# A change to a kernel

A Trainium2 kernel in raw Bass. Each change is traced through the code before it is run; then its result is given, and at the end why.

## The inputs

From the reference program:

~~~python
kernel_name = 'mk_gnn_resnorm_d4_gnn_r32_0ce99b'
~~~

The reference program's inputs, by name, type and shape:

~~~text
x: float32 [3125, 128]
src: int32 [50000]
dst: int32 [50000]
edge_attr_128: float32 [50000, 128]
edge_attr_4: float32 [50000, 4]
edge_attr_8: float32 [50000, 8]
edge_type_32: int32 [50000]
node_type_16: int32 [3125]
L0_gnn_Wk: float32 [2, 16, 128, 128]
L0_gnn_Wq: float32 [2, 16, 128, 128]
L0_gnn_Wv: float32 [2, 16, 128, 128]
L0_gnn_Wa: float32 [2, 16, 128, 128]
L0_gnn_Watt: float32 [2, 8, 32, 16, 16]
L0_gnn_Wmsg: float32 [2, 8, 32, 16, 16]
L0_gnn_pri: float32 [2, 8, 32]
L0_gnn_skip: float32 [2, 16]
L0_gnn_ln_g: float32 [2, 128]
L0_gnn_ln_b: float32 [2, 128]
L0_gnn_ff_w: float32 [128, 128]
L0_gnn_ff_b: float32 [128]
L1_gnn_We: float32 [128, 128]
L1_gnn_be: float32 [128]
L1_gnn_W1: float32 [256, 128]
L1_gnn_b1: float32 [128]
L1_gnn_W2: float32 [128, 128]
L1_gnn_b2: float32 [128]
L2_gnn_W_up_s: float32 [32, 32]
L2_gnn_W_up_v: float32 [32, 32]
L2_gnn_A1: float32 [8, 64]
L2_gnn_b1: float32 [64]
L2_gnn_A2: float32 [64, 64]
L2_gnn_b2: float32 [64]
L2_gnn_A3: float32 [64, 128]
L2_gnn_W_out_s: float32 [64, 32]
L2_gnn_W_out_v: float32 [64, 32]
L3_gnn_W1: float32 [128, 128]
L3_gnn_b1: float32 [128]
L3_gnn_g1: float32 [128]
L3_gnn_bt1: float32 [128]
L3_gnn_W2: float32 [128, 128]
L3_gnn_b2: float32 [128]
L3_gnn_g2: float32 [128]
L3_gnn_bt2: float32 [128]
~~~

## The kernel

This version passes the check below. Parts that the changes do not touch are left out, as marked.

~~~python
# ... lines 1 to 7 stand in the diff
P = 128
N, E = 3125, 50000
NT = -(-N // P)
NP = NT * P
W = 512
# ... lines 13 to 16 left out
NC = NP // CH
TILES = EP // P
STREAMS, BLOCK, SEEK = 56, 8, 8
TURNS, BLOCKS = TILES // STREAMS, STREAMS // BLOCK
EARLY_TURNS = 13
SEEKS = (range(13, 30), range(30, TILES // SEEK))
COUNTS = {"qkv0": range(0, 24), "tab0": range(24, 152), "att0": range(152, 176), "upd0": range(176, 196),
          "qkv1": range(196, 220), "tab1": range(220, 348), "att1": range(348, 372), "upd1": range(372, TILES)}
EXT = N + 1
# ... lines 26 to 31 stand in the diff
PIECES = 16
FIRST_WIPES = 12
EARLY_WIPES = 21
# ... lines 35 to 38 left out
CHUNK = 4
# ... lines 40 to 45 left out
    def sb(self, name, shape, dt=F32):
        return self.stack.enter_context(self.nc.sbuf_tensor(f"{self.tag}_{name}", shape, dt))
    def ps(self, name, shape=(P, W)):
        return self.stack.enter_context(self.nc.psum_tensor(f"{self.tag}_{name}", list(shape), F32))
    def sem(self, name):
        s = self.nc.alloc_semaphore(f"{self.tag}_{name}")
        self.sems.append(s)
        return s
# ... lines 54 to 77 left out
def at(q, k, d):
    return q + (k + d) // 4, (k + d) % 4
def linked(eng, sem):
    return linked_from(eng, sem, 0)
def linked_from(eng, sem, begins):
    done = [begins]
    def link(ins):
        done[0] += 1
        ins.then_inc(sem, 1)
        eng.wait_ge(sem, done[0])
    return link
def constants(nc, K):
    with Stage(nc, "cst") as s:
# ... lines 91 to 93 left out
        head, tile, part = s.sb("head", [P, P], I32), s.sb("tile", [P, HS], I32), s.sb("part", [P, 1], I32)
        headf, tilef = s.sb("headf", [P, P]), s.sb("tilef", [P, HS])
        low, high = s.sb("low", [P, 1], I32), s.sb("high", [P, 1], I32)
# ... lines 97 to 99 left out
        def _(pool):
# ... lines 101 to 115 left out
            link(nc.gpsimd.iota(part[:, :], pattern=[[0, 1]], base=0, channel_multiplier=1))
# ... lines 117 to 120 left out
        def _(dve):
            dve.wait_ge(made, 15)
            done = [15]
            def link(ins):
# ... lines 125 to 130 stand in the diff
            link(nc.vector.tensor_scalar(high[:, :], part[:, :], 3, None, ALU.arith_shift_right))
            link(nc.vector.tensor_copy(lowf[:, :], low[:, :]))
            link(nc.vector.tensor_copy(highf[:, :], high[:, :]))
# ... lines 134 to 137 left out
def prepare(nc, K, D, hx, w):
    C = EP // P
    with Stage(nc, "idx") as s:
        searchable, typed, loaded, tiles_in, fetched, wiper, formed, opened, made = (
            s.sem(x) for x in ("searchable", "typed", "loaded", "tiles_in", "fetched", "wiper", "formed", "opened", "made"))
        marked, ranked, counted, celled, degreed, sought = (
            s.sem(x) for x in ("marked", "ranked", "counted", "celled", "degreed", "sought"))
# ... lines 145 to 147 left out
        based, placed_rows, kinded, alphaed, gated, numbered, blank, sent, filled, rows_in = (
            s.sem(x) for x in ("based", "placed_rows", "kinded", "alphaed", "gated", "numbered", "blank", "sent", "filled", "rows_in"))
# ... lines 150 to 153 left out
        bias = s.sb("bias", [P, C], BF16)
# ... lines 155 to 184 left out
        bank, shift, place, base, kind, alpha = (s.ps(x) for x in ("bank", "shift", "place", "base", "kind", "alpha"))
        S = search_space(s)
# ... lines 187 to 190 left out
        def _(sp):
            sp.wait_ge(wiper, 1)
            for i in range(2):
                part = slice(i * SLOTS // 2, (i + 1) * SLOTS // 2)
                sp.dma_start(slots_d[:, part, :], K.zero[:, 0:SLOTS // 2 * ROW].rearrange("p (t d) -> p t d", d=ROW)).then_inc(blank, 16)
# ... lines 196 to 200 left out
        def _(act):
# ... lines 202 to 218 left out
            act.dma_start(D.start_bias.rearrange("(p c) -> p c", p=P), bias[:, :]).then_inc(marks_out, 16)
# ... lines 220 to 223 left out
            nc.scalar.activation(K.rank_own[:, :, :].rearrange("p j g -> p (j g)"), bank[:, 0:TILES], ACT.Copy).then_inc(kept, 1)
# ... lines 225 to 227 left out
            for l in range(LAYERS):
                nc.scalar.activation(gates[:, l, :], gate[:, l:l + 1].broadcast_to([NTYPES, P]), ACT.Copy).then_inc(gated, 1)
            load_projection(nc, K, D, act, 0, w)
            act.wait_ge(degreed, 1)
            with nc.allow_non_contiguous_dma(reason="one number of each node"):
                act.dma_start(D.degree.rearrange("(t p) -> p t", p=P), K.degree[:, :]).then_inc(stored, 16)
# ... lines 234 to 238 left out
        def _(pool):
            nc.gpsimd.iota(node_i[:, :], pattern=[[P, NT]], base=0, channel_multiplier=1).then_inc(fetched, 1)
            nc.gpsimd.memset(K.zero[:, :], 0.0).then_inc(wiper, 1)
# ... lines 242 to 267 left out
        def _(pe):
# ... lines 269 to 286 left out
            pe.wait_ge(counted, 1)
# ... lines 288 to 293 left out
        def _(dve):
# ... lines 295 to 328 left out
            dve.wait_ge(numbered, 2)
# ... lines 330 to 364 left out
            dve.sem_inc(counted, 1)
# ... lines 366 to 384 left out
            for i in range(EARLY_TURNS):
                search(nc, K, dve, S, i, i)
            dve.wait_ge(filled, 16)
# ... lines 388 to 399 stand in the diff
        sp.dma_start(rows[:, i * WIPE:(i + 1) * WIPE], K.zero[:, 0:WIPE]).then_inc(K.cleared, 16)
def load_chunks(nc, K, D, sp):
    short, whole = (G - (CHUNKS - 1) * CHUNK) * J * HEADS, (CHUNKS - 1) * CHUNK * W
# ... lines 403 to 407 left out
def search_space(s):
    S = Names()
    S.sought, S.weighed, S.counted, S.placed = (s.sem(x) for x in ("s_sought", "s_weighed", "s_counted", "s_placed"))
    S.seek = [s.ps(f"seek{u}") for u in range(2)]
    S.equal = [s.sb(f"equal{u}", [P, P]) for u in range(2)]
    S.found, S.again, S.away = (s.sb(x, [P, SEEK]) for x in ("found", "again", "away"))
    return S
def lay_cells(nc, K, pe, S, i, turn):
    half = SEEK // 2
    for h in range(2):
        if i >= 1:
            pe.wait_ge(S.weighed, (2 * (i - 1) + h + 1) * half)
        for j in range(half):
            col = turn * SEEK + h * half + j
            last = nc.tensor.transpose(S.seek[h][:, j * P:(j + 1) * P], K.cell[:, col:col + 1].broadcast_to([P, P]), K.ident[:, :])
        last.then_inc(S.sought, 1)
def search(nc, K, dve, S, i, turn):
    half = SEEK // 2
    for k in range(SEEK):
        col = turn * SEEK + k
        if k % half == 0:
            dve.wait_ge(S.sought, 2 * i + k // half + 1)
        if k == 0 and i >= 1:
            dve.wait_ge(S.counted, 5 * i)
        if i * SEEK + k >= 2:
            dve.wait_ge(S.weighed, i * SEEK + k - 1)
        nc.vector.scalar_tensor_tensor(S.equal[k % 2][:, :], S.seek[k // half][:, k % half * P:(k % half + 1) * P],
                                       K.cell[:, col:col + 1], K.before[:, :], ALU.is_equal, ALU.mult,
# ... lines 436 to 442 stand in the diff
    nc.vector.tensor_tensor(S.away[:, :], K.spare[:, turn * SEEK % STREAMS:turn * SEEK % STREAMS + SEEK], K.cell[:, part], ALU.subtract).then_inc(S.counted, 1)
    dve.wait_ge(S.counted, 5 * i + 3)
    nc.vector.tensor_tensor(S.away[:, :], S.away[:, :], S.again[:, :], ALU.mult).then_inc(S.counted, 1)
    dve.wait_ge(S.counted, 5 * i + 4)
    nc.vector.tensor_tensor(S.away[:, :], S.away[:, :], K.cell[:, part], ALU.add).then_inc(S.counted, 1)
    dve.wait_ge(S.counted, 5 * i + 5)
    nc.vector.tensor_copy(K.place[:, part], S.away[:, :]).then_inc(S.placed, 1)
# ... lines 450 to 455 left out
def project(nc, K, D, l, hx, w, wk, wv, rows, outs, seeks, turns):
    M = 3 * P
    n, tiles, RO = SLOTS // J, -(-NT // J), 4
    with Stage(nc, f"qkv{l}") as s:
# ... lines 460 to 466 left out
        acc = [s.ps(f"acc{j}") for j in range(J)]
# ... lines 468 to 470 left out
        S = search_space(s)
# ... lines 472 to 492 left out
        def _(pool):
            nc.gpsimd.memset(wk[:, :, :], 0.0).then_inc(w_zeroed, 1)
            nc.gpsimd.memset(wv[:, :, :], 0.0).then_inc(w_zeroed, 1)
            if l == 0:
                pool.wait_ge(K.wiped, 16 * (3 * NT - 1))
# ... lines 498 to 540 left out
        def _(act):
            def turn_out(k):
# ... lines 543 to 545 left out
                nc.scalar.activation(turn[k % 2][:, :], flip[k % 2][:, :], ACT.Copy).then_inc(copied, 1)
# ... lines 547 to 572 left out
def update(nc, K, D, l, hx, store, next_w, turns):
# ... lines 574 to 576 left out
    with Stage(nc, f"upd{l}") as s:
# ... lines 578 to 580 left out
        less, mixed, counted, summed, rooted, over, shifted, normed, graded, stored = (
# ... lines 582 to 595 left out
        acc = [s.ps(f"acc{u}") for u in range(2)]
        STACK, R, FEATS = P // 16, 2, 4
# ... lines 598 to 614 left out
        def part(k):
# ... lines 616 to 701 left out
        def _(act):
# ... lines 703 to 727 left out
            def root(r):
                act.wait_ge(summed, HALF * (r + 1))
                nc.scalar.activation(sd[:, half(r)], mv[:, half(r), 1:2].rearrange("p j o -> p (j o)"), ACT.Sqrt,
                                     bias=K.eps[:, 0:1]).then_inc(rooted, 1)
# ... lines 732 to 824 left out
def first_rows(nc, K, D, tag, x, out):
    with Stage(nc, tag) as s:
# ... lines 827 to 830 left out
        h_turned, h_copied, mapped, added, counted, summed, rooted, over, normed = (
# ... lines 832 to 845 left out
        acc, res = ([s.ps(f"{x}{u}") for u in range(2)] for x in ("acc", "res"))
# ... lines 847 to 874 left out
        def _(pe):
# ... lines 876 to 896 left out
            def join(k):
# ... lines 898 to 910 left out
                for j in range(m):
                    at = slice(j * P, (j + 1) * P)
# ... lines 913 to 927 left out
        def _(act):
# ... lines 929 to 938 left out
            for k in range(n):
# ... lines 940 to 953 left out
                nc.scalar.activation(sd[u][:, 0:m], mv[u][:, 0:m, 1:2].rearrange("p j o -> p (j o)"), ACT.Sqrt,
                                     bias=K.eps[:, 0:1]).then_inc(rooted, 1)
# ... lines 956 to 1011 left out
def next_rows(nc, K, D, tag, x, cols=None, weight=None, through=None, rows=None, scale=None, dram=None, final=None):
    with Stage(nc, tag) as s:
        n = -(-NT // J)
        sums_in = [s.sem(f"sums_in{k}") for k in range(n)]
        loaded, mapped, split, held, added, counted, summed, rooted, over, normed = (
# ... lines 1017 to 1029 left out
        acc, res = ([s.ps(f"{x}{u}") for u in range(2)] for x in ("acc", "res"))
# ... lines 1031 to 1103 left out
        def _(act):
            def copy_x(k):
# ... lines 1106 to 1109 left out
                nc.scalar.activation(x_turn[u][:, 0:size], x_flip[u][:, 0:size], ACT.Copy).then_inc(x_copied, 1)
            for k in range(n + 1):
                if k >= 1 and through is not None:
                    copy_x(k - 1)
                if k < n:
# ... lines 1115 to 1118 left out
                    nc.scalar.activation(sd[u][:, 0:m], mv[u][:, 0:m, 1:2].rearrange("p j o -> p (j o)"), ACT.Sqrt,
                                         bias=K.eps[:, 0:1]).then_inc(rooted, 1)
# ... lines 1121 to 1126 left out
        def _(dve):
# ... lines 1128 to 1148 left out
            for k in range(n):
# ... lines 1150 to 1164 left out
                last.then_inc(counted, 1)
                dve.wait_ge(counted, k + 1)
# ... lines 1167 to 1174 left out
                nc.vector.reciprocal(rs[u][:, 0:m], sd[u][:, 0:m]).then_inc(over, 1)
# ... lines 1176 to 1178 left out
                if k >= 1 and through is not None:
                    keep(k - 1)
            if through is not None:
                keep(n - 1)
def adjacency(nc, K, D, tag, rows, out, spare, low_part, relu_bias=None, prepare=None, residual=None, residual_bias=None):
    R = 4
    with Stage(nc, tag) as s:
# ... lines 1186 to 1192 stand in the diff
        span_high, span_low, marks = s.sb("span_high", [STREAMS, P], F32R), s.sb("span_low", [STREAMS, P], F32R), s.sb("marks", [STREAMS, N + N % 2], F32R)
        topped, halved, spanned = s.sem("topped"), s.sem("halved"), s.sem("spanned")
        col = s.sb("col", [P, 1])
        n = -(-N // W)
        acc = [s.ps(f"acc{c}") for c in range(n)]
        ext = s.ps("ext")
        zeroed, weights_in, made = s.sem("zeroed"), s.sem("weights_in"), s.sem("made")
        up, *down = prepare or (None,)
        tmp = [s.sb(f"tmp{i}", [P, 32]) for i in range(2)]
        bias_in, biased, root_made, scale_made, scale_out = (
            s.sem(x) for x in ("bias_in", "biased", "root_made", "scale_made", "scale_out"))
        next_bias = s.sb("next_bias", [P, P])
        root = s.sb("root", [P, NT])
        out_scale = 1.0 / (10.0 * (2 * 32) ** 0.5)
        matrix = D.matrix[0:NP * AW, :].rearrange("(t p c) o -> t p (c o)", p=P, c=AW)
        block = s.block()
        def part(c):
            return slice(c * W, min(N, c * W + W))
# ... lines 1211 to 1224 stand in the diff
                if i == R - 1 and residual is not None:
                    sp.dma_start(next_bias[:, :], residual_bias.partition_broadcast(P)).then_inc(bias_in, 16)
                if i == R and prepare is not None:
                    sp.wait_ge(scale_made, 1)
                    with nc.allow_non_contiguous_dma(reason="one number of each node"):
                        sp.dma_start(D.scale.rearrange("(t p) -> p t", p=P), K.isd_rows[:, :]).then_inc(scale_out, 16)
                if i == R - 1 and prepare is not None:
# ... lines 1232 to 1240 left out
            if prepare is not None:
                sp.wait_ge(scale_out, 16)
        @block.gpsimd
        def _(pool):
            nc.gpsimd.iota(ids, pattern=[[1, N + N % 2]], base=0, channel_multiplier=0).then_inc(numbered, 1)
            nc.gpsimd.memset(out[:, N:NP], 0.0).then_inc(padded, 1)
            pool.wait_ge(padded, 1)
            if prepare is not None:
                for m in (up, *down, *tmp):
                    nc.gpsimd.memset(m[:, :], 0.0).then_inc(zeroed, 1)
        @block.tensor
# ... lines 1252 to 1264 stand in the diff
                    last.then_inc(ended, 1)
                for own in (high, low):
                    for c in range(n):
                        if i == NT - 1 and own is low and c == 0:
                            pe.wait_ge(taken, 1)
                            nc.tensor.transpose(ext[0:STREAMS, P:2 * P], ends[:, :], K.ident[:, :]).then_inc(tipped, 1)
                        last = add(i, c, own)
                last.then_inc(used, 1)
            pe.wait_ge(copied, 1)
            pe.wait_ge(hot, 1)
            for c in range(n):
                m = even(c).stop - even(c).start
                nc.tensor.matmul(acc[c][:, 0:m], span_high[:, :], marks[:, even(c)], start=False, stop=False)
# ... lines 1278 to 1292 stand in the diff
                dve.wait_ge(weights_in, 16 * 12)
                link = linked(dve, made)
                link(nc.vector.tensor_scalar(up[:, :], up[:, :], 32 ** -0.5, None, ALU.mult))
                link(nc.vector.tensor_scalar(down[0][0:32, 0:32], tmp[0][0:32, :], out_scale, None, ALU.mult))
                for i in range(3):
                    blk = slice(32 + 32 * i, 64 + 32 * i)
# ... lines 1299 to 1304 stand in the diff
            nc.vector.tensor_copy(span_high[:, :], ext[0:STREAMS, P:2 * P]).then_inc(spanned, 1)
            dve.wait_ge(spanned, 1)
            nc.vector.tensor_tensor(span_low[:, :], ext[0:STREAMS, P:2 * P], span_high[:, :].bitcast(F32), ALU.subtract).then_inc(copied, 1)
            if relu_bias is None:
                for c in range(n):
                    dve.wait_ge(summed, c + 1)
                    nc.vector.tensor_tensor(out[:, part(c)], acc[c][:, 0:part(c).stop - part(c).start], K.isd[:, part(c)],
                                            ALU.mult).then_inc(done, 1)
        if relu_bias is not None:
            @block.scalar
# ... lines 1315 to 1322 stand in the diff
                    nc.scalar.activation(out[:, part(c)], acc[c][:, 0:part(c).stop - part(c).start], ACT.Relu,
                                         bias=col[:, 0:1]).then_inc(done, 1)
def count_tiles(nc, K, D, pool, tiles, added):
    for n, col in enumerate(tiles):
# ... lines 1327 to 1329 left out
        nc.gpsimd.indirect_dma_start(D.matrix, bass.IndirectOffsetOnAxis(ap=K.place[:, col:col + 1], axis=0),
                                     K.count[:, col:col + 1], None, compute_op=ALU.add).then_inc(added[b % BLOCKS], 16)
# ... lines 1332 to 1334 left out
def relation_table(nc, K, D, tag, wk, wv, key, value, query, turns, mark_chunks):
    Q = 4
    with Stage(nc, tag) as s:
# ... lines 1338 to 1341 left out
        part = [s.sb(f"part{q}", [P, RELS // Q, 2 * P]) for q in range(Q)]
# ... lines 1343 to 1368 left out
        def _(sp):
            sp.dma_start(D.query_nodes.rearrange("(t p) d -> p t d", p=P), query[:, :, 0:P]).then_inc(query_out, 16)
            def tile(t):
                for q in range(Q):
                    sp.wait_ge(evac_low, t * 8 + 2 * q + 2)
                    sp.wait_ge(evac_high, t * 8 + 2 * q + 2)
                    sp.dma_start(table[bass.ds(t, 1), :, q * 8:q * 8 + 8, :].rearrange("t p r d -> (t p) r d"),
                                 part[q][:, :, :]).then_inc(stored[q], 16)
# ... lines 1377 to 1403 left out
        def _(act):
            def load(t, u):
                if not (isinstance(t, int) and t < 2):
                    act.wait_ge(product, (t - 1) * 16)
                nc.scalar.activation(kv[u][:, 0, :], key[:, bass.ds(t * P, P)], ACT.Copy).then_inc(node_in, 1)
                nc.scalar.activation(kv[u][:, 1, :], value[:, bass.ds(t * P, P)], ACT.Copy).then_inc(node_in, 1)
            def tile(t, u):
                for c in range(8):
# ... lines 1412 to 1416 left out
                    nc.scalar.activation(quad_columns(c // 2, 2 + c % 2),
                                         bank[c // 2 % 2 * 4 + 2 + c % 2][:, :].rearrange("p (n r d) -> p n r d", n=2, d=QUAD),
                                         ACT.Copy).then_inc(evac_high, 1)
# ... lines 1420 to 1436 left out
def attention(nc, K, D, tag, l, spare, turns):
# ... lines 1438 to 1440 left out
    with Stage(nc, tag) as s:
# ... lines 1442 to 1455 left out
        bias, same = K.chunk_bias, K.chunk_same
# ... lines 1457 to 1484 left out
        decay, share, own, past, peer, mine, less_own = (x[:, 0:TILES] for x in hall[3:10])
# ... lines 1486 to 1611 left out
        def _(act):
# ... lines 1613 to 1626 left out
            def weigh(h):
# ... lines 1628 to 1631 left out
                at = h % CHUNK * J * HEADS
# ... lines 1633 to 1685 left out
        def _(dve):
# ... lines 1687 to 1692 left out
            def score(g):
# ... lines 1694 to 1703 left out
                at = g % CHUNK * J * HEADS
                nc.vector.tensor_reduce(logit[c % 2][:, at:at + J * HEADS], prod[g % 2][:, :, :].rearrange("p j (n d) -> p (j n) d", d=HS),
                                        AX.X, ALU.add).then_inc(reduced, 1)
            def find_top(c):
                n, u = width(c), c % 2
                at = slice(c * P, (c + 1) * P)
# ... lines 1710 to 1713 left out
                nc.vector.tensor_tensor_scan(rise[0:n, :], bias[0:n, at], pt[u][0:n, 0:P], -BIG, ALU.add, ALU.max).then_inc(rising, 1)
# ... lines 1715 to 1717 left out
                nc.vector.tensor_tensor_scan(top[u][0:n, ::-1], bias[0:n, after][:, ::-1], rise[0:n, ::-1], -BIG, ALU.add, ALU.max).then_inc(topped, 1)
# ... lines 1719 to 1722 left out
            def count_up(c):
                n, u = width(c), c % 2
                at = slice(c * P, (c + 1) * P)
# ... lines 1726 to 1729 left out
                nc.vector.tensor_tensor_scan(tally[u][0:n, 1, :], same[0:n, at], weight[u][0:n, :], 0.0, ALU.mult, ALU.add).then_inc(tallied, 1)
# ... lines 1731 to 1739 left out
            def share_out(h):
# ... lines 1741 to 1744 left out
                at = h % CHUNK * J * HEADS
# ... lines 1746 to 1791 left out
            for i, (here, run) in enumerate(((first_sum, run_sum), (first_den, run_den))):
                nc.vector.tensor_tensor(here, here, own, ALU.mult).then_inc(opened, 1)
# ... lines 1794 to 1807 left out
def graph_layers(nc, K, D, tag, x, first, sums, normal, low_part, diagonal):
    R = 4
    with Stage(nc, tag) as s:
        cells_in = [s.sem(f"cells_in{r}") for r in range(R)]
        used, ended, taken, tipped, copied, summed, evened, counted, pooled, rooted, coined = (
# ... lines 1813 to 1819 stand in the diff
        lows = [low_part[:, :].rearrange("p (t d) -> p t d", d=P), s.sb("low1", [P, NT, P], F32R)]
        span_high, span_low, marks = s.sb("span_high", [STREAMS, P], F32R), s.sb("span_low", [STREAMS, P], F32R), s.sb("marks", [STREAMS, N + N % 2], F32R)
        topped, halved, spanned = s.sem("topped"), s.sem("halved"), s.sem("spanned")
        ends = s.sb("ends", [P, STREAMS])
        n, steps = -(-N // W), -(-NT // J)
# ... lines 1825 to 1830 left out
        acc = [s.ps(f"acc{c}") for c in range(n)]
        ext = s.ps("ext")
        matrix = D.matrix[0:NP * AW, :].rearrange("(t p c) o -> t p (c o)", p=P, c=AW)
        block = s.block()
        def part(c):
            return slice(c * W, min(N, c * W + W))
        def whole(c):
# ... lines 1838 to 1844 stand in the diff
            return acc[n - 2 + k % 2]
        @block.sync
        def _(sp):
            for l in range(2):
                for i, v in enumerate(D.l3[l][1:]):
                    sp.dma_start(cols[:, l, i:i + 1], v.rearrange("(p o) -> p o", o=1)).then_inc(cols_in, 16)
# ... lines 1851 to 1857 stand in the diff
                        sp.dma_start(next_shift[:, :], D.l3[1][3].partition_broadcast(P)).then_inc(shift_in, 16)
        @block.gpsimd
        def _(pool):
            nc.gpsimd.iota(ids, pattern=[[1, N + N % 2]], base=0, channel_multiplier=0).then_inc(numbered, 1)
            nc.gpsimd.memset(sums[:, N:NP], 0.0).then_inc(padded, 1)
            pool.wait_ge(padded, 1)
        @block.tensor
        def _(pe):
            def add(l, i, own, c):
                m = even(c).stop - even(c).start
                if l and i == 0 and own is highs[l]:
# ... lines 1869 to 1884 stand in the diff
                        last.then_inc(ended, 1)
                    for own in (highs[l], lows[l]):
                        for c in range(n):
                            if i == NT - 1 and own is lows[l] and c == 0:
                                pe.wait_ge(taken, l + 1)
                                nc.tensor.transpose(ext[0:STREAMS, P:2 * P], ends[:, :], K.ident[:, :]).then_inc(tipped, 1)
                            last = add(l, i, own, c)
                    last.then_inc(used, 1)
                pe.wait_ge(copied, l + 1)
                pe.wait_ge(hot, 1)
                for c in range(n):
                    m = even(c).stop - even(c).start
                    nc.tensor.matmul(acc[c][:, 0:m], span_high[:, :], marks[:, even(c)], start=False, stop=False)
                    nc.tensor.matmul(acc[c][:, 0:m], span_low[:, :], marks[:, even(c)], start=False, stop=True).then_inc(summed, 1)
                if l == 0:
                    pe.wait_ge(weight_in, 16)
                    pe.wait_ge(evened, n)
                    for k in range(steps):
# ... lines 1903 to 1907 left out
                                                    weight[:, :], start=True, stop=True)
                        last.then_inc(mapped, 1)
        @block.scalar
# ... lines 1911 to 1918 stand in the diff
                act.wait_ge(padded, 1)
                for c in range(n):
                    if l == 0:
                        nc.scalar.activation(normal[:, whole(c)], sums[:, whole(c)], ACT.Relu,
                                             scale=gain[:, 0:1], bias=off[:, 0:1]).then_inc(lit, 1)
                        if c >= 2:
                            act.wait_ge(kept, c - 1)
                            nc.scalar.activation(highs[1][:, tiles(c - 2), :], second[:, tiles(c - 2), :], ACT.Copy).then_inc(topped, 1)
                    elif c % 2 == 0:
                        nc.scalar.activation(normal[:, whole(c)], sums[:, whole(c)], ACT.Identity, bias=off[:, 1:2]).then_inc(lit, 1)
                if l == 0:
                    for k in range(steps - 2, steps):
                        act.wait_ge(kept, k + 1)
# ... lines 1932 to 1949 stand in the diff
                nc.vector.tensor_copy(span_high[:, :], ext[0:STREAMS, P:2 * P]).then_inc(spanned, 1)
                dve.wait_ge(spanned, l + 1)
                nc.vector.tensor_tensor(span_low[:, :], ext[0:STREAMS, P:2 * P], span_high[:, :].bitcast(F32), ALU.subtract).then_inc(copied, 1)
                for c in range(n):
                    m = part(c).stop - part(c).start
                    dve.wait_ge(summed, l * n + c + 1)
                    nc.vector.tensor_tensor(sums[:, part(c)], acc[c][:, 0:m], K.isd[:, part(c)], ALU.mult).then_inc(evened, 1)
                    if c >= 1:
                        dve.wait_ge(evened, l * n + c)
                        nc.vector.bn_stats(stat[:, l, c - 1, :], sums[:, part(c - 1)]).then_inc(counted, 1)
                dve.wait_ge(evened, l * n + n)
                nc.vector.bn_stats(stat[:, l, n - 1, :], sums[:, part(n - 1)]).then_inc(counted, 1)
# ... lines 1962 to 1967 stand in the diff
                dve.wait_ge(rooted, l + 1)
                link(nc.vector.reciprocal(rs[:, l:l + 1], sd[:, l:l + 1]))
                link(nc.vector.tensor_tensor(gain[:, l:l + 1], rs[:, l:l + 1], scale, ALU.mult))
                if l == 0:
                    link(nc.vector.scalar_tensor_tensor(off[:, 0:1], off[:, 0:1], gain[:, 0:1], shift, ALU.mult, ALU.add))
                    for k in range(steps):
                        dve.wait_ge(mapped, k + 1)
                        m = tiles(k).stop - tiles(k).start
                        nc.vector.tensor_tensor(second[:, tiles(k), :], bank(k)[:, 0:m * P].rearrange("p (t d) -> p t d", d=P),
                                                K.isd_rows[:, tiles(k)].unsqueeze(2).broadcast_to([P, m, P]), ALU.mult).then_inc(kept, 1)
                        if k >= 1:
                            halve(1, k - 1, second)
                    halve(1, steps - 1, second)
# ... lines 1981 to 1984 left out
def messages(nc, K, D, tag, down):
    RR, RS, RO = 8, 8, 6
    with Stage(nc, tag) as s:
# ... lines 1988 to 2083 left out
        def _(act):
# ... lines 2085 to 2091 left out
            def copy_up(g):
                for n in range(2):
# ... lines 2094 to 2096 left out
                    nc.scalar.activation(un[g % 2][n][:, :], pu[n][:, :], ACT.Copy).then_inc(upcopied, 1)
            def copy_out(g):
# ... lines 2099 to 2102 left out
                nc.scalar.activation(out[k][:, :, :].rearrange("p j d -> p (j d)"), pback[:, :], ACT.Copy).then_inc(copied, 1)
# ... lines 2104 to 2169 left out
def build(nc, D, out):
    def dram(name, shape, dt=F32):
        return nc.dram_tensor(name, shape, dt).ap()
    D.same = dram("same", (EP,), U8)
    D.start_bias = dram("start_bias", (EP,), BF16)
    D.rank = dram("rank", (EP,), U8)
    D.query_nodes = dram("query_nodes", (NP, P))
# ... lines 2177 to 2183 stand in the diff
    D.rows = dram("rows", (NP, P))
    D.slots = dram("slots", (SLOTS * P, ROW))
    D.qkv = dram("qkv", (SLOTS * P, 3 * P))
    D.h_slots = dram("h_slots", (SLOTS * P, P))
    D.hidden = dram("hidden", (P, EP // 2))
    K = Names()
    with ExitStack() as stack:
        def sb(name, shape, dt=F32, st=stack):
            return st.enter_context(nc.sbuf_tensor(name, shape, dt))
        K.ident, K.mean, K.spread = (sb(x, [P, P]) for x in ("ident", "meanm", "spread"))
        K.mask16 = sb("mask16", [P, HS])
        K.eps, K.ones, K.pid = sb("eps", [P, 1]), sb("ones", [P, 1]), sb("pid", [P, 1])
        K.end, K.start = sb("end", [P, NT], I32), sb("start", [P, NT], I32)
# ... lines 2197 to 2203 stand in the diff
        wide = sb("a", [P, NP])
        a = wide[:, 0:NP]
        with ExitStack() as inner:
            hx = sb("hx", [P, SLOTS, ROW], st=inner)
            K.end_slot = sb("end_slot", [P, SLOTS], I32, st=inner)
            K.kvrow, K.first_node, K.first_end = sb("kvrow", [P, TILES], I32, st=inner), sb("first_node", [G, J], I32, st=inner), sb("first_end", [G, J], I32, st=inner)
            K.rank_own, K.link, K.cont = sb("rank_own", [P, J, G], st=inner), sb("link", [P, TILES], st=inner), sb("cont", [P, TILES], st=inner)
            K.chunk_bias, K.chunk_same = (sb(x, [P, CHUNKS * P + 1], BF16, st=inner) for x in ("chunk_bias", "chunk_same"))
            K.kinds, K.alpha = sb("kinds", [P, SLOTS // J], I32, st=inner), sb("alpha", [P, LAYERS, SLOTS], st=inner)
            K.cleared, K.wiped, K.chunked = (nc.alloc_semaphore(x) for x in ("cleared", "wiped", "chunked"))
            K.zero = wide
# ... lines 2215 to 2230 left out
            nc.clear_and_free_semaphores([K.cleared, K.wiped, K.chunked])
# ... lines 2232 to 2245 left out
        K.isd, diagonal = sb("isd", [P, NP]), sb("diagonal", [P, P])
# ... lines 2247 to 2286 left out
    D = Names()
    for name, a in arrays.items():
        ap = nc.dram_tensor(f"in_{name}", a.shape, mybir.dt.from_np(a.dtype), kind="ExternalInput").ap()
        D.__dict__[name] = ap
    D.l3 = [(D.L3_gnn_W1, D.L3_gnn_b1, D.L3_gnn_g1, D.L3_gnn_bt1), (D.L3_gnn_W2, D.L3_gnn_b2, D.L3_gnn_g2, D.L3_gnn_bt2)]
# ... lines 2292 to 2295 left out
~~~

## The check

Each version is built for the chip and then run in the instruction-level simulator with its race detector on. The run must end, and the outputs must be finite and agree with the reference within bounds. A version can fail by a data race, a semaphore race, a deadlock, NaN or inf, wrong values, a read of memory that it has not written, or a refusal by the build. The simulator fills memory that was never written with NaN and refuses most reads of bytes that still belong to an earlier tile. The race detector takes semaphore waits and drains, with what follows from them, as order. Queue order serves between TensorE's matmuls and transposes, except in the row-tile case below; on another engine it does not order a compute instruction's write after an earlier compute instruction's read, whatever the distance. It also counts as data races, when nothing orders them, two engines on one PSUM bank and 32-partition quadrant, reads included; two matmuls from different row tiles of one tiling mode into one bank and quadrant; and two Pool instructions in which different Q7 cores both read or both write the same 16 partitions, the cores being counted from each operand's start partition. A wait on an engine's compute instruction covers its earlier compute instructions. Most reads of SBUF or PSUM bytes last written under another tensor's name are refused, padding included.

## Change 1, to the kernel above

~~~diff
--- before.py
+++ after.py
@@ -1,7 +1,8 @@
 from contextlib import ExitStack
 import concourse.bass as bass
 import concourse.mybir as mybir
-F32, I32, BF16, U8, F32R = mybir.dt.float32, mybir.dt.int32, mybir.dt.bfloat16, mybir.dt.uint8, mybir.dt.float32r
+F32, I32, BF16, F16, U8, F32R = (
+    mybir.dt.float32, mybir.dt.int32, mybir.dt.bfloat16, mybir.dt.float16, mybir.dt.uint8, mybir.dt.float32r)
 ALU = mybir.AluOpType
 ACT = mybir.ActivationFunctionType
 AX = mybir.AxisListType
@@ -26,6 +27,7 @@
 AW = -(-(EXT + STREAMS) // 32) * 32
 NTYPES, RELS, HEADS, HS, LAYERS = 16, 32, 8, 16, 2
 SLOTS = 40
+CUT = 1536
 BIG = 1.0e30
 FAR = 1.0e6
 QUAD = 2 * HS
@@ -125,6 +127,7 @@
                 done[0] += 1
                 ins.then_inc(made, 1)
                 dve.wait_ge(made, done[0])
+            link(nc.vector.tensor_copy(K.ident16[:, :], K.ident[:, :]))
             link(nc.vector.tensor_copy(K.pid[:, :], pid[:, :]))
             link(nc.vector.tensor_copy(K.spare[:, :], spare[:, :]))
             link(nc.vector.tensor_scalar(low[:, :], part[:, :], HEADS - 1, None, ALU.bitwise_and))
@@ -388,12 +391,13 @@
             link(nc.vector.tensor_copy(K.end_slot[:, :], hx[:, :, P:P + 1].rearrange("p t o -> p (t o)")))
 def wipe_matrix(nc, K, D, sp, rows):
     cells = D.matrix[0:NP * AW, :].rearrange("(k p c) o -> k p (c o)", p=P, c=AW)
+    blank = K.zero[:, :].bitcast(F16)
     for i in rows:
         own = slice(i * P, min(N, i * P + P))
         if i:
-            sp.dma_start(cells[i][:, 0:own.start], K.zero[:, 0:own.start]).then_inc(K.wiped, 16)
-        sp.dma_start(cells[i][:, own], K.ident[:, 0:own.stop - own.start]).then_inc(K.wiped, 16)
-        sp.dma_start(cells[i][:, own.stop:AW], K.zero[:, own.stop:AW]).then_inc(K.wiped, 16)
+            sp.dma_start(cells[i][:, 0:own.start], blank[:, 0:own.start]).then_inc(K.wiped, 16)
+        sp.dma_start(cells[i][:, own], K.ident16[:, 0:own.stop - own.start]).then_inc(K.wiped, 16)
+        sp.dma_start(cells[i][:, own.stop:AW], blank[:, own.stop:AW]).then_inc(K.wiped, 16)
 def clear_queries(nc, K, D, sp, pieces):
     rows = D.query_rows.rearrange("(p c) d -> p (c d)", p=P)
     for i in pieces:
@@ -436,7 +440,7 @@
                                        accum_out=S.found[:, k:k + 1]).then_inc(S.weighed, 1)
     part = slice(turn * SEEK, (turn + 1) * SEEK)
     dve.wait_ge(S.weighed, (i + 1) * SEEK)
-    nc.vector.tensor_copy(K.count[:, part], S.found[:, :]).then_inc(S.counted, 1)
+    nc.vector.tensor_scalar(K.count[:, part], S.found[:, :], 256.0, None, ALU.min).then_inc(S.counted, 1)
     nc.vector.tensor_scalar(S.again[:, :], S.found[:, :], 256.0, None, ALU.is_ge).then_inc(S.counted, 1)
     if i >= 1:
         dve.wait_ge(S.placed, i)
@@ -1186,7 +1190,9 @@
         cells_in = [s.sem(f"cells_in{r}") for r in range(R)]
         used, ended, taken, tipped, copied, summed, numbered, hot, loaded, done, padded = (
             s.sem(x) for x in ("used", "ended", "taken", "tipped", "copied", "summed", "numbered", "hot", "loaded", "done", "padded"))
-        cells = [s.sb(f"cells{r}", [P, AW]) for r in range(R)]
+        cells = [s.sb(f"cells{r}", [P, AW], F16) for r in range(R)]
+        counts = [s.sb(f"counts{r}", [P, AW], F32R) for r in range(2)]
+        left, right = s.sem("left"), s.sem("right")
         ids = spare[0:STREAMS, 0:N + N % 2].bitcast(I32)
         ends = s.sb("ends", [P, STREAMS])
         high, low = s.sb("high", [P, NT, P], F32R), low_part[:, :].rearrange("p (t d) -> p t d", d=P)
@@ -1211,14 +1217,24 @@
         def tiles(k):
             return slice(k * J, min(NT, k * J + J))
         steps = -(-NT // J)
-        counts = [cell[:, :].bitcast(F32R) for cell in cells]
+        def widen_left(dve, t):
+            if t >= 2:
+                dve.wait_ge(used, t - 1)
+            dve.wait_ge(cells_in[t % R], 16 * (t // R + 1))
+            nc.vector.tensor_copy(counts[t % 2][:, 0:CUT], cells[t % R][:, 0:CUT]).then_inc(left, 1)
+        def widen_right(act, t):
+            if t >= 2:
+                act.wait_ge(used, t - 1)
+            act.wait_ge(cells_in[t % R], 16 * (t // R + 1))
+            nc.scalar.activation(counts[t % 2][:, CUT:AW], cells[t % R][:, CUT:AW], ACT.Copy).then_inc(right, 1)
         def even(c):
             return slice(c * W, min(N + N % 2, c * W + W))
         @block.sync
         def _(sp):
             for i in range(NT):
                 if i >= R:
-                    sp.wait_ge(used, i - R + 1)
+                    sp.wait_ge(left, i - R + 1)
+                    sp.wait_ge(right, i - R + 1)
                 sp.dma_start(cells[i % R][:, :], matrix[i]).then_inc(cells_in[i % R], 16)
                 if i == 0 and relu_bias is not None:
                     sp.dma_start(col[:, :], relu_bias.rearrange("(p o) -> p o", o=1)).then_inc(loaded, 16)
@@ -1252,13 +1268,14 @@
         def _(pe):
             def add(i, c, own):
                 m = even(c).stop - even(c).start
-                return nc.tensor.matmul(acc[c][:, 0:m], own[:, i, :], counts[i % R][:, even(c)],
+                return nc.tensor.matmul(acc[c][:, 0:m], own[:, i, :], counts[i % 2][:, even(c)],
                                         start=i == 0 and own is high, stop=False)
             def add_ends(i):
-                nc.tensor.matmul(ext[:, 0:STREAMS], high[:, i, :], counts[i % R][:, EXT:EXT + STREAMS], start=i == 0, stop=False)
-                return nc.tensor.matmul(ext[:, 0:STREAMS], low[:, i, :], counts[i % R][:, EXT:EXT + STREAMS], start=False, stop=i == NT - 1)
+                nc.tensor.matmul(ext[:, 0:STREAMS], high[:, i, :], counts[i % 2][:, EXT:EXT + STREAMS], start=i == 0, stop=False)
+                return nc.tensor.matmul(ext[:, 0:STREAMS], low[:, i, :], counts[i % 2][:, EXT:EXT + STREAMS], start=False, stop=i == NT - 1)
             for i in range(NT):
-                pe.wait_ge(cells_in[i % R], 16 * (i // R + 1))
+                pe.wait_ge(left, i + 1)
+                pe.wait_ge(right, i + 1)
                 pe.wait_ge(halved, i // J + 1)
                 last = add_ends(i)
                 if i == NT - 1:
@@ -1278,15 +1295,20 @@
                 nc.tensor.matmul(acc[c][:, 0:m], span_low[:, :], marks[:, even(c)], start=False, stop=True).then_inc(summed, 1)
         @block.vector
         def _(dve):
-            dve.wait_ge(numbered, 1)
             for k in range(steps):
                 dve.wait_ge(topped, k + 1)
                 nc.vector.tensor_tensor(low[:, tiles(k), :], rows[:, tiles(k), :], high[:, tiles(k), :].bitcast(F32), ALU.subtract).then_inc(halved, 1)
+                widen_left(dve, k)
+            dve.wait_ge(numbered, 1)
             nc.vector.tensor_scalar(marks[:, :], ids, K.last[:, 0:1], None, ALU.is_equal).then_inc(hot, 1)
+            for i in range(steps, 10):
+                widen_left(dve, i)
             if residual is not None:
                 dve.wait_ge(bias_in, 16)
                 nc.vector.tensor_tensor(residual[:, :, :], residual[:, :, :], next_bias[:, :].unsqueeze(1).broadcast_to([P, NT, P]),
                                         ALU.add).then_inc(biased, 1)
+            for i in range(10, 16):
+                widen_left(dve, i)
             if prepare is not None:
                 dve.wait_ge(root_made, 1)
                 nc.vector.reciprocal(K.isd_rows[:, :], root[:, :]).then_inc(scale_made, 1)
@@ -1299,6 +1321,8 @@
                     link(nc.vector.tensor_scalar(down[0][blk, blk], tmp[0][blk, :], out_scale, None, ALU.mult))
                     link(nc.vector.tensor_scalar(down[1][0:32, blk], tmp[1][0:32, :], out_scale, None, ALU.mult))
                     link(nc.vector.tensor_scalar(down[1][blk, 0:32], tmp[1][blk, :], out_scale * 3 ** -0.5, None, ALU.mult))
+            for i in range(16, NT):
+                widen_left(dve, i)
             dve.wait_ge(ended, 1)
             nc.vector.tensor_copy(ends[:, :], ext[:, 0:STREAMS]).then_inc(taken, 1)
             dve.wait_ge(tipped, 1)
@@ -1315,8 +1339,11 @@
             def _(act):
                 for k in range(steps):
                     nc.scalar.activation(high[:, tiles(k), :], rows[:, tiles(k), :], ACT.Copy).then_inc(topped, 1)
+                    widen_right(act, k)
                 if prepare is not None:
                     nc.scalar.activation(root[:, :], K.degree[:, :], ACT.Sqrt, bias=K.ones[:, 0:1]).then_inc(root_made, 1)
+                for i in range(steps, NT):
+                    widen_right(act, i)
                 act.wait_ge(loaded, 16)
                 for c in range(n):
                     act.wait_ge(summed, c + 1)
@@ -1813,7 +1840,9 @@
             s.sem(x) for x in ("used", "ended", "taken", "tipped", "copied", "summed", "evened", "counted", "pooled", "rooted", "coined"))
         numbered, hot, padded, cols_in, weight_in, shift_in, biased, warmed, lit, mapped, kept, moved = (
             s.sem(x) for x in ("numbered", "hot", "padded", "cols_in", "weight_in", "shift_in", "biased", "warmed", "lit", "mapped", "kept", "moved"))
-        cells = [s.sb(f"cells{r}", [P, AW]) for r in range(R)]
+        cells = [s.sb(f"cells{r}", [P, AW], F16) for r in range(R)]
+        counts = [s.sb(f"counts{r}", [P, AW], F32R) for r in range(2)]
+        left, right = s.sem("left"), s.sem("right")
         second = s.sb("second", [P, NT, P])
         ids = normal[0:STREAMS, 0:N + N % 2].bitcast(I32)
         highs = [s.sb(f"high{l}", [P, NT, P], F32R) for l in range(2)]
@@ -1838,7 +1867,16 @@
             return slice(c * W, min(NP, c * W + W))
         def tiles(k):
             return slice(k * J, min(NT, k * J + J))
-        counts = [cell[:, :].bitcast(F32R) for cell in cells]
+        def widen_left(dve, t):
+            if t >= 2:
+                dve.wait_ge(used, t - 1)
+            dve.wait_ge(cells_in[t % R], 16 * (t // R + 1))
+            nc.vector.tensor_copy(counts[t % 2][:, 0:CUT], cells[t % R][:, 0:CUT]).then_inc(left, 1)
+        def widen_right(act, t):
+            if t >= 2:
+                act.wait_ge(used, t - 1)
+            act.wait_ge(cells_in[t % R], 16 * (t // R + 1))
+            nc.scalar.activation(counts[t % 2][:, CUT:AW], cells[t % R][:, CUT:AW], ACT.Copy).then_inc(right, 1)
         def even(c):
             return slice(c * W, min(N + N % 2, c * W + W))
         def bank(k):
@@ -1851,7 +1889,8 @@
                 for i in range(NT):
                     t = l * NT + i
                     if t >= R:
-                        sp.wait_ge(used, t - R + 1)
+                        sp.wait_ge(left, t - R + 1)
+                        sp.wait_ge(right, t - R + 1)
                     sp.dma_start(cells[t % R][:, :], matrix[i]).then_inc(cells_in[t % R], 16)
                     if l == 0 and i == R - 1:
                         sp.dma_start(weight[:, :], D.l3[1][0]).then_inc(weight_in, 16)
@@ -1869,16 +1908,17 @@
                     pe.wait_ge(evened, c + 1)
                     if c >= n - 2:
                         pe.wait_ge(kept, steps)
-                return nc.tensor.matmul(acc[c][:, 0:m], own[:, i, :], counts[(l * NT + i) % R][:, even(c)],
+                return nc.tensor.matmul(acc[c][:, 0:m], own[:, i, :], counts[(l * NT + i) % 2][:, even(c)],
                                         start=i == 0 and own is highs[l], stop=False)
             def add_ends(l, i):
-                at = counts[(l * NT + i) % R][:, EXT:EXT + STREAMS]
+                at = counts[(l * NT + i) % 2][:, EXT:EXT + STREAMS]
                 nc.tensor.matmul(ext[:, 0:STREAMS], highs[l][:, i, :], at, start=i == 0, stop=False)
                 return nc.tensor.matmul(ext[:, 0:STREAMS], lows[l][:, i, :], at, start=False, stop=i == NT - 1)
             for l in range(2):
                 for i in range(NT):
                     t = l * NT + i
-                    pe.wait_ge(cells_in[t % R], 16 * (t // R + 1))
+                    pe.wait_ge(left, t + 1)
+                    pe.wait_ge(right, t + 1)
                     pe.wait_ge(halved, l * steps + i // J + 1)
                     last = add_ends(l, i)
                     if i == NT - 1:
@@ -1911,8 +1951,16 @@
         def _(act):
             for k in range(steps):
                 nc.scalar.activation(highs[0][:, tiles(k), :], first[:, tiles(k), :], ACT.Copy).then_inc(topped, 1)
+                widen_right(act, k)
             nc.scalar.activation(warm[:, :], K.ones[:, :], ACT.Sqrt).then_inc(warmed, 1)
+            for t in range(steps, NT + 1):
+                widen_right(act, t)
             for l in range(2):
+                if l == 0:
+                    widen_right(act, NT + 1)
+                else:
+                    for t in range(NT + 2, 2 * NT):
+                        widen_right(act, t)
                 act.wait_ge(pooled, l + 1)
                 nc.scalar.activation(sd[:, l:l + 1], mv[:, l, 1:2], ACT.Sqrt, bias=K.eps[:, 0:1]).then_inc(rooted, 1)
                 act.wait_ge(coined, 5 if l == 0 else 7)
@@ -1932,18 +1980,26 @@
                         nc.scalar.activation(highs[1][:, tiles(k), :], second[:, tiles(k), :], ACT.Copy).then_inc(topped, 1)
         @block.vector
         def _(dve):
-            dve.wait_ge(numbered, 1)
             def halve(l, k, rows):
                 dve.wait_ge(topped, l * steps + k + 1)
                 nc.vector.tensor_tensor(lows[l][:, tiles(k), :], rows[:, tiles(k), :], highs[l][:, tiles(k), :].bitcast(F32), ALU.subtract).then_inc(halved, 1)
             for k in range(steps):
                 halve(0, k, first)
+                widen_left(dve, k)
+            dve.wait_ge(numbered, 1)
             nc.vector.tensor_scalar(marks[:, :], ids, K.last[:, 0:1], None, ALU.is_equal).then_inc(hot, 1)
+            for t in range(steps, 10):
+                widen_left(dve, t)
             dve.wait_ge(shift_in, 16)
             nc.vector.tensor_tensor(x[:, :, :], x[:, :, :], next_shift[:, :].unsqueeze(1).broadcast_to([P, NT, P]), ALU.add).then_inc(biased, 1)
             dve.wait_ge(cols_in, 48 * 2)
             link = linked(dve, coined)
+            for t in range(10, NT + 1):
+                widen_left(dve, t)
             for l in range(2):
+                if l:
+                    for t in range(NT + 2, 2 * NT):
+                        widen_left(dve, t)
                 dve.wait_ge(ended, l + 1)
                 nc.vector.tensor_copy(ends[:, :], ext[:, 0:STREAMS]).then_inc(taken, 1)
                 dve.wait_ge(tipped, l + 1)
@@ -1962,6 +2018,8 @@
                 dve.wait_ge(counted, (l + 1) * n)
                 nc.vector.bn_aggr(mv[:, l, :], stat[:, l, :, :].rearrange("p c s -> p (c s)")).then_inc(pooled, 1)
                 dve.wait_ge(pooled, l + 1)
+                if l == 0:
+                    widen_left(dve, NT + 1)
                 bias, scale, shift = (cols[:, l, i:i + 1] for i in range(3))
                 link(nc.vector.tensor_tensor(mean[:, l:l + 1], mv[:, l, 0:1], bias, ALU.add))
                 link(nc.vector.tensor_tensor(off[:, l:l + 1], bias, mean[:, l:l + 1], ALU.subtract))
@@ -2177,7 +2235,7 @@
     D.degree = dram("degree", (NP,))
     D.scale = dram("scale", (NP,))
     D.query_rows = dram("query_rows", (EP, P))
-    D.matrix = dram("matrix", (NP * AW + (STREAMS + SEEK) * P, 1))
+    D.matrix = dram("matrix", (NP * AW + (STREAMS + SEEK) * P, 1), F16)
     D.table = dram("table", (NP * RELS, 2 * P))
     D.att_sums = dram("att_sums", (EP, P + HEADS))
     D.sums = dram("sums", (EP, P))
@@ -2197,7 +2255,8 @@
         K.degree, K.has = sb("degree_sb", [P, NT]), sb("has", [P, NT])
         K.all_ones = sb("all_ones", [P, P])
         K.before, K.upto, K.spare = sb("before", [P, P]), sb("upto", [P, P]), sb("spare", [P, STREAMS + SEEK])
-        K.cell, K.count, K.place = sb("cell", [P, TILES]), sb("count", [P, TILES]), sb("place", [P, TILES], I32)
+        K.cell, K.count, K.place = sb("cell", [P, TILES]), sb("count", [P, TILES], F16), sb("place", [P, TILES], I32)
+        K.ident16 = sb("ident16", [P, P], F16)
         K.last = sb("last", [STREAMS, 1])
         K.isd_rows, K.slot = sb("isd_rows", [P, NT]), sb("slot", [P, NT], I32)
         constants(nc, K)
~~~

### Trace

1. Hunks in order.
 - Imports: F16 added. Constant CUT = 1536.
 - `constants`: a linked DVE copy of K.ident into K.ident16.
 - `wipe_matrix`: F16 sources, `blank` being a bitcast of K.zero, and K.ident16.
 - `search`: K.count is written with `min` 256, now in F16.
 - `adjacency` buffers: cells F16 x4, counts F32R x2, semaphores left and right.
 - `adjacency` helpers: widen_left (DVE, columns 0:1536) and widen_right (ACT, columns 1536:3200).
 - `adjacency` SP: a slot is reused on left/right instead of used.
 - `adjacency` PE: waits left/right and reads counts[i % 2].
 - `adjacency` DVE and ACT: widening is interleaved with the other work, and `numbered` is waited later.
 - `graph_layers`: the same set of changes over 50 tiles.
 - `build`: D.matrix F16, K.count F16, K.ident16 added.

2. `constants`. `link` raises done from 15 and waits after each step, so the extra copy shifts the later values by one consistently. K.ident comes from the pool's work behind `made` 15. K.ident16 is written before `wipe_matrix`, in a later stage. The DVE-side wait closes this within the printed lines.

3. `wipe_matrix`. AW = ceil((3126+56)/32)*32 = 3200, NT = 25, NP = 3200. `blank` has 6400 F16 columns and 3200 are used; zero bits stay zero under the bitcast. Source and destination are both F16, so there is no cast, which the Trainium skill reserves for GpSimd DMAs. The DMA count is still 3*25-1 = 74, matching `16 * (3 * NT - 1)`. Closed.

4. `search` and the counts. Would F16 lose a count? Entries of 256 or more are sent to spare cells by S.again, and the rest are small integers, exact in F16. Repeated additions of 256 to a spare cell, "once per turn" at most, add up to far less than F16's maximum. The indirect accumulate has an F16 source and an F16 destination and is issued from gpsimd, the engine the skill requires for accumulation. Whether the builder has an extra rule for F16 accumulation cannot be settled from the printed lines; this stays a small risk.

5. Space. Old cells take 4*3200*4 = 51200 bytes per partition. New cells take 4*3200*2 = 25600 and counts take 2*3200*4 = 25600, again 51200. K.ident16 adds 256 bytes and K.count halves. No growth of concern.

6. Operands. DVE `tensor_copy` and ACT Copy read F16 and write F32R in SBUF, both legal uses. Columns 0:1536 and 1536:3200 together cover the whole tile, including EXT:EXT+56 = 3126:3182. No unwritten read arises.

7. `adjacency`, slots. widen t >= 2 waits `used` >= t-1, meaning tile t-2's matmuls are done, so counts[t % 2] is free. PE tile i waits left and right >= i+1. SP tile i >= 4 waits left and right >= i-3, so both readers of cells[i % 4] are done. The DVE trips are 0..6, 7..9, 10..15, 16..24, which is 25; the ACT trips are 0..6 and 7..24, also 25. No data race is seen.

8. `numbered` moved. The iota writes `spare`, and only `marks` reads it as ids; the wait still stands before `marks`. `halve` writes low and reads rows and high. No dependence is lost.

9. `adjacency`, progress. Does anything SP waits for now sit behind tiles that SP has not yet issued? R = 4. The unchanged SP loop has, after issuing tile i:
`if i == R and prepare is not None:` then `sp.wait_ge(scale_made, 1)`.
So with prepare given, SP issues tiles 0 to 4 and then stops at i = 4 until scale_made is 1.
 - scale_made comes from DVE: `dve.wait_ge(root_made, 1)`, then `nc.vector.reciprocal(K.isd_rows[:, :], root[:, :]).then_inc(scale_made, 1)`. In the new order this stands after widen_left for tiles 0..15.
 - root_made comes from ACT, after the loop `for k in range(steps)`, which now calls `widen_right(act, k)` for k = 0..6 (steps = ceil(25/4) = 7, tiles(k) spanning J = 4).

10. By hand. SP issues tiles 0..3 with no slot wait. At i = 4 it waits left >= 1 and right >= 1, which tile 0's widening gives. It issues tile 4 into cells[0], then waits scale_made.
 - DVE: k = 0..4 halve and widen. At k = 4, cells_in[0] >= 32 is met by tile 4, and used >= 3 by PE finishing tile 2.
 - DVE at k = 5: used >= 4 is met once tile 3 is done. Then `dve.wait_ge(cells_in[t % R], 16 * (t // R + 1))` asks cells_in[1] >= 32. Only tile 1 has arrived there, giving 16. Tile 5 would be issued at SP i = 5.
 - ACT at k = 5: the same wait on cells_in[1] >= 32, so root_made is never raised.
 - PE finishes tile 4 and waits left >= 6.
SP waits on DVE; DVE and ACT wait on SP's tile 5. The cycle is closed and depends on no timing.

11. Did the old order have this cycle? Old DVE did the halves, marks and the residual add (bias_in issued at i = 3), then the reciprocal. Old ACT took root right after the copies to high. Neither waited on cells_in, so scale_made came independently of later tiles. The change creates the cycle.

12. Is prepare ever given? The call sites are left out. K.isd_rows is read in `graph_layers`, and its only printed write is the reciprocal under `if prepare is not None`; D.scale is likewise stored only there. So a call with prepare is strongly indicated.

13. `graph_layers`, briefly. The left trips are 0..6, 7..9, 10..25, then 26 after pooled, then 27..49: 50 in all. The right trips are 0..6, 7..25, 26, 27..49: 50. Tile 25 is widened before `ended` with used >= 24, and tile 26 needs used >= 25, which PE reaches once `taken` is given. weight_in is issued at i = 3. No cycle is seen in the printed waits.

14. Weighing. Data order, space, operand types and F16 exactness hold. The F16 accumulate leaves only a slight chance of a build refusal. The certain fault is in `adjacency` with prepare: SP held at i = 4 on scale_made, while DVE and ACT wait for tile 5. The forecast is that the run stops in a deadlock there.

Verdict before the run: it deadlocks (chance of passing: 4 in 100).

### Result

The version deadlocked.

~~~text
DeadlockException: Deadlock detected!
simulate(): machine quiescent with 9 timeline(s) still parked — deadlock:
  Core 0: SP waits for DVE, DVE waits for SP.
  The program has branches, so an instruction said to be still to come may never run.
  Core 0: SP is stuck at I-26245 (DMACopy, kernel.py:1246): nb_scale_made (Sem126) is 0 and must be >= 1. DVE I-26879 (Reciprocal, kernel.py:1314) would add 1, but comes 24 instructions after I-26841, where DVE is stuck.
  Core 0: DVE is stuck at I-26841 (TensorCopy, kernel.py:1224): nb_cells_in1 (Sem101) is 16 and must be >= 32. SP I-26248 (DMACopy, kernel.py:1238) would add 16, but comes 2 instructions after I-26245, where SP is stuck; 4 more instructions would add to it.
  Core 0: PL is stuck at I-27048 (EventSemaphore, just before kernel.py:63): barrier_Pool_Activation_PE_DVE_SP_gather (Sem96) is 0 and must be >= 4. ACT I-27039 (Drain, just after kernel.py:1350) would add 1, but comes 50 instructions after I-26959, where ACT is stuck; 47 more instructions would add to it.
  Core 0: PE is stuck at I-26416 (EventSemaphore, just before kernel.py:1274): nb_left (Sem115) is 5 and must be >= 6. DVE I-26841 (TensorCopy, kernel.py:1224) would add 1, but DVE is stuck at it; 19 more instructions would add to it.
  Core 0: ACT is stuck at I-26959 (Ac
~~~

## Trying a fix

Steps 9 and 10 found it: SP waits for `nb_scale_made` before tile 5, while DVE's `widen_left` needs `nb_cells_in1` at 32, which tile 5 brings. PE's `nb_left` at 5 follows; ACT's line is cut. The `scale_made` wait must stand after SP issues tile 15.

~~~diff
--- before.py
+++ after.py
@@ -1241,5 +1241,5 @@
                 if i == R - 1 and residual is not None:
                     sp.dma_start(next_bias[:, :], residual_bias.partition_broadcast(P)).then_inc(bias_in, 16)
-                if i == R and prepare is not None:
+                if i == 5 * R and prepare is not None:
                     sp.wait_ge(scale_made, 1)
                     with nc.allow_non_contiguous_dma(reason="one number of each node"):
~~~

SP issues tile 20 only after `left` reaches 17, and DVE writes `K.isd_rows` before that widening, so the `scale_made` wait no longer closes a cycle. The DMA still runs once, and `scale_out` is still waited at the end. The bias and weight loads stay at `R - 1`. No space is added. What remains is a race or a second fault in `graph_layers`, whose widening counts close at 50 on both engines. Chance of passing: 84 in 100.

The patched version deadlocked.

~~~text
DeadlockException: Deadlock detected!
simulate(): machine quiescent with 5 timeline(s) still parked — deadlock:
  Core 0: DVE waits for SP, SP waits for DVE.
  The program has branches, so an instruction said to be still to come may never run.
  Core 0: DVE is stuck at I-37740 (EventSemaphore, just before kernel.py:1874): gcn_cols_in (Sem118) is 48 and must be >= 96. SP I-36380 (DMACopy, kernel.py:1888) would add 16, but comes 22 instructions after I-36348, where SP is stuck; 2 more instructions would add to it.
  Core 0: SP is stuck at I-36348 (EventSemaphore, just before kernel.py:1894): gcn_left (Sem127) is 10 and must be >= 11. DVE I-37741 (TensorCopy, kernel.py:1874) would add 1, but comes 1 instruction after I-37740, where DVE is stuck; 39 more instructions would add to it.
[cut]
~~~

### A second try, on top of the first

The first fault is gone; the run now stops in `graph_layers`, in a deadlock it hid. `gcn_cols_in` is 48 and must be 96. SP loads three columns at the head of each layer, 48 per layer, so the second 48 comes only after tile 24. DVE asks for `48 * 2` before the added `for t in range(10, NT + 1):`. With ten tiles widened, SP passes `left` >= 10, issues tile 13, and is stuck on `left` >= 11 for tile 14. The late layer 1 load was harmless when SP waited on `used`; the change put widenings behind that wait. Step 13 missed it. The wait must follow tile 25's widening and precede the first use of `cols`. SP issues layer 1's columns before tile 25, so below that loop it closes no cycle.

~~~diff
--- before.py
+++ after.py
@@ -1993,8 +1993,8 @@
             dve.wait_ge(shift_in, 16)
             nc.vector.tensor_tensor(x[:, :, :], x[:, :, :], next_shift[:, :].unsqueeze(1).broadcast_to([P, NT, P]), ALU.add).then_inc(biased, 1)
-            dve.wait_ge(cols_in, 48 * 2)
             link = linked(dve, coined)
             for t in range(10, NT + 1):
                 widen_left(dve, t)
+            dve.wait_ge(cols_in, 48 * 2)
             for l in range(2):
                 if l:
~~~

The loop ends with `left` at 26, and SP, which needs only 21 for tile 24 and 22 for tile 25, has issued all six columns by then. `cols` is first read by DVE after `pooled`, still behind the wait. Counts on `coined` and `left` are unchanged, and no space is added. `weight_in` and `shift_in` come at `R - 1`. Left-out waits or a later stage could still hide a fault. Chance of passing: 86 in 100.

The patched version passed the check.

Both fixes hold in the simulator (not run on a chip), and order and overlap are kept except that the `D.scale` store moves from behind tile 4 to behind tile 20, nearer its closing wait. Two statements are too strong. "must stand after SP issues tile 15" holds only while the reciprocal stays behind `widen_left` 15. "The wait must follow tile 25's widening" is false: tile 24 needs `left` >= 21, so behind tile 20's widening is enough.

## Why change 1 failed

The rule comes from the code and the runs: a semaphore wait never ends when the raises that can come without it do not reach its count, the others coming only after that wait itself, be it through another engine's wait. Before the change the root, the reciprocal and the `cols_in` wait stood behind no wait for `cells_in`, and SP reused a slot on `used`, which PE raised without DVE's widening. The same rule decides the second fault: a wait for a late load must not stand before work that the loading queue needs in order to reach that load. A chip would hang too. The Trainium skill's page on debugging hangs lists unsatisfiable semaphore waits as a cause (not run).

The trace in hindsight. The forecast was right, and steps 9 and 10 decided it.

Step 13 is false: "No cycle is seen in the printed waits". The first try's run reached the second deadlock in `graph_layers`, between SP's late `cols` loads and DVE's widening. The patched version has moved that wait behind tile 25 and passes.

Step 4's "once per turn" is a guess. Step 12 inferred the call from left-out sites; the message confirms it. The pass settles the F16 accumulation for the build.

To carry over. When a compute engine is inserted into a load ring, check every wait of the loading queue, and every load it issues late, against what that engine must finish first; repeat this for each stage that received the change.
